# A change to a kernel

A Trainium2 kernel in raw Bass for eight cores. Each change is traced through the code before it is run; then its result is given, and at the end why.

## The inputs

From the reference program:

~~~python
kernel_name = 'mk_conv_preact_d4_conv_nhwc256_r4_4f69e1'
~~~

The reference program's inputs, by name, type and shape, before any split over the cores:

~~~text
x: float32 [2, 64, 64, 64]
L0_conv_kernel: float32 [3, 3, 2, 32, 64]
L0_conv_bias: float32 [64]
L1_conv_W: float32 [64, 64]
L2_conv_W: float32 [64, 64]
L3_conv_W_in: float32 [256, 64]
L3_conv_conv_w: float32 [128, 1, 4]
L3_conv_conv_b: float32 [128]
L3_conv_W_out: float32 [64, 128]
~~~

## The kernel

This version passes the check below. Parts that the changes do not touch are left out, as marked.

~~~python
from contextlib import ExitStack
import concourse.bass as bass
from concourse import mybir
F32 = mybir.dt.float32
F16 = mybir.dt.float16
U32 = mybir.dt.uint32
ALU = mybir.AluOpType
ACT = mybir.ActivationFunctionType
CORES = 8
B, IMG, C = 2, 64, 64
SHARES = CORES // B
T = IMG * IMG
HALVES = 2
HC = HALVES * C
HT = T // HALVES
HROWS = IMG // HALVES
QT = T // SHARES
SEAMS = SHARES
CTX = C // 2
LAYERS = 2
BANK = 512
CHUNKS = HT // BANK
TILES = T // 128
HTILES = HT // 128
DI = 128
TAPS = 4
GN_EPS = 1e-5
SIM_EPS = 1e-12
XN_SCALE = 256.0
P_SCALE = 2.0 ** 14
RELU_SCALE = P_SCALE ** 0.5 / XN_SCALE ** 2
T_SCALE = 16.0
EXPONENT = 0x7F800000
STEP_TILES = 4
GROUPS = T // BANK
PCOLS = STEP_TILES * BANK
COLUMNS = 2
QUAD = 32
QUADS = 128 // QUAD
def blocks_in_order():
    order = []
    for g in range(0, GROUPS, COLUMNS):
        own = range(g, g + COLUMNS)
        inner = [(a, q) for a in own for q in own if q <= a]
        if g:
            inner.sort(key=lambda block: block[0] == block[1])
            order += inner + [(a, q) for a in range(g + COLUMNS, GROUPS) for q in own]
        else:
            order += [(a, q) for q in own for a in range(q, CHUNKS)]
            order += [(a, q) for a in range(CHUNKS, GROUPS) for q in own]
    return order
BLOCKS = blocks_in_order()
STEPS = len(BLOCKS)
QUARTERED = [step for step, (a, g) in enumerate(BLOCKS) if a == g and COLUMNS <= g < GROUPS - COLUMNS]
TURNED = [step for step, (a, g) in enumerate(BLOCKS) if a != g or step in QUARTERED]
HALF_BANK = BANK // 2
HALF_TILES = STEP_TILES // 2
QUARTER = HALF_TILES * HALF_BANK
QUARTERED_COLS = PCOLS - QUARTER
AHEAD, MORE_AHEAD = 2, 3
TURN_LAG = 2
R_SLOTS, P_SLOTS, Q_SLOTS, TURN_SLOTS = 3, 4, 3, 4
PAIRS = (0, 2)
Y_BANKS, Z_BANKS = (4, 5), (6, 7)
PARTIALS = [(g, a) for g in range(0, GROUPS, COLUMNS) for a in range(g + COLUMNS, GROUPS)]
def is_turned(step):
    return step in TURNED
def columns_of(step, tile):
    return HALF_BANK if step in QUARTERED and tile < HALF_TILES else BANK
def tiles_of(weights, step, e):
    if step not in QUARTERED:
        return weights[:, e * 2 * BANK:(e + 1) * 2 * BANK].rearrange("p (z c n) -> p z c n", z=HALF_TILES, c=2)
    if e == 0:
        return weights[:, 0:QUARTER].rearrange("p (z c n) -> p z c n", z=HALF_TILES, c=1)
    return weights[:, QUARTER:QUARTERED_COLS].rearrange("p (c z n) -> p z c n", z=HALF_TILES, c=2)
def made_cols(step):
    return slice(0, QUARTERED_COLS if step in QUARTERED else PCOLS)
def turned_before(step):
    return sum(k < step for k in TURNED)
def similar_until(step):
    return min(step + AHEAD + (step >= MORE_AHEAD), STEPS - 1) + 1
def squared_by_dve(step):
    return step == 0
def steps_done(kind, layer, step, others=False):
    return sum((kind(i) != others) * (layer + (i <= step)) for i in range(STEPS))
def partial_of(step):
    a, g = BLOCKS[step]
    first = g - g % COLUMNS
    return PARTIALS.index((first, a)) if a >= first + COLUMNS else None
def sum_order():
    order = []
    for step in range(STEPS + TURN_LAG):
        if is_turned(step - TURN_LAG):
            a, g = BLOCKS[step - TURN_LAG]
            n = partial_of(step - TURN_LAG)
            order.append(("turned", step - TURN_LAG, ("y", a) if n is None else ("z", n)))
        if step < STEPS:
            order.append(("direct", step, ("y", BLOCKS[step][1])))
    return order
SUMS = sum_order()
FIRST_SUM = {to: (kind, step) for kind, step, to in reversed(SUMS)}
LAST_SUM = {to: (kind, step) for kind, step, to in SUMS}
EMPTIED = [[] for _ in range(STEPS)]
for kind, step, to in SUMS:
    if LAST_SUM[to] == (kind, step):
        EMPTIED[min(step + (TURN_LAG if kind == "turned" else 0) + 1, STEPS - 1)].append(to)
def group_of(to):
    return PARTIALS[to[1]][1] if to[0] == "z" else to[1]
LAST_TO = ("y", GROUPS - 1)
LAST_BANKS = (Y_BANKS[(GROUPS - 1) % len(Y_BANKS)], PAIRS[0])
LAST_ADDED = {group_of(to): to for added in EMPTIED for to in added}
FIRST_KEYS = {a: step for step, (a, g) in reversed(list(enumerate(BLOCKS)))}
FIRST_QUERIES = {g: step for step, (a, g) in reversed(list(enumerate(BLOCKS)))}
NORMED = (3, 2, 0, 1)
VALUES_ORDER = (3, 2, 0, 1)
SQUARED_BY_ACT = (slice(0, BANK), slice(BANK, 2 * BANK), slice(2 * BANK, 2 * BANK + BANK // 2))
SQUARED_BY_DVE = (slice(3 * BANK, HT), slice(2 * BANK + BANK // 2, 3 * BANK))
LOW_AHEAD_OF_POOL = 2
SPREAD_BANKS = (4, 5)
VBATCH = 4
VALUE_BATCHES = HTILES // VBATCH
ROWS = BANK // IMG
LEAD = TAPS
STRIP_ROWS = HROWS + 2
TAP_ROWS = {0: 0, 2: CTX, 1: 2 * CTX}
CENTRE_ROW = 3 * CTX
NORM_PACK = 4
LAST_ROW = (HTILES // NORM_PACK - 1) * HALVES
CONST_WIDTHS = (128, HC, 128, LAST_ROW + 32, SEAMS)
START_WARM = 13
STRIPS_SHARED = 2
PLACED_WIDTHS = (3 * C, LAYERS * HC, 1)
WARM_PRODUCTS = ((0, 8), (10, 3), (6, 8), (10, 12))
OWN = 4
PIECE = QT // OWN
def half_of(h):
    return slice(h * C, (h + 1) * C)
def chunk(n):
    return slice(n * BANK, (n + 1) * BANK)
SHARED_COLS = [chunk(n) for n in range(CHUNKS - 1)] + [
    slice(HT - BANK, HT - BANK // 2), slice(HT - BANK // 2, HT)]
WITHIN_HALVES = (slice(0, BANK // 2), slice(BANK // 2, BANK))
SPARE_BANK = 5
def conv_bank(n, within):
    return SPARE_BANK if n == CHUNKS - 1 and within.start >= BANK // 2 else n
def own_piece(n):
    return slice(n * PIECE, (n + 1) * PIECE)
def strip_part(n):
    return 0 if n == 0 else n * ROWS + 2, (n + 1) * ROWS + 2
STRIP_INNER = slice(1, IMG - 1)
STRIP_EDGES = (
# ... lines 152 to 156 left out
    def __init__(self, eng, sem):
        self.eng, self.sem, self.n = eng, sem, 0
    def link(self, ins):
        self.n += 1
        ins.then_inc(self.sem, 1)
        self.eng.wait_ge(self.sem, self.n)
def build(nc, x, x_strips, constants, placed_weights, w_in, dw_w, dw_b, w_out, out):
    with ExitStack() as ctx:
        def sb(name, shape, dt=F32):
            return ctx.enter_context(nc.sbuf_tensor(name, shape, dt))
        def sem(name):
            return ctx.enter_context(nc.semaphore(name))
        X = sb("X", [HC, HT])
        Xn = sb("Xn", [HC, HT])
        Hn, Hsq = sb("Hn", [HC, HT]), sb("Hsq", [HC, HT])
        XS = sb("XS", [128, T], F16)
        XR = sb("XR", [128, T], F16)
        consts = sb("consts", [128, sum(CONST_WIDTHS)])
        starts = [sum(CONST_WIDTHS[:i]) for i in range(len(CONST_WIDTHS))]
        ident, quad_mean, strip_mean, tile_rows, mask = (
            consts[:, a:a + n] for a, n in zip(starts, CONST_WIDTHS))
# ... lines 178 to 202 left out
        w_outT = sb("w_outT", [DI, C])
        bn = sb("bn", [HC, len(SHARED_COLS), 6])
        mv = sb("mv", [HC, 2])
        gmean = sb("gmean", [HC, 1])
# ... lines 207 to 218 left out
        TW = sb("TW", [128, HALVES, HTILES, C])
# ... lines 220 to 228 left out
        before = sb("before", [HC, TAPS - 1])
# ... lines 230 to 233 left out
        PS = ctx.enter_context(nc.psum_tensor("PS", [128, 8, BANK], F32))
        def value_sums(v):
            return PS[:, v, :].rearrange("p (k h d) -> p h k d", h=HALVES, d=C)
# ... lines 237 to 257 left out
        keys_moved = [sem(f"keys{i}_moved") for i in range(CHUNKS)]
        queries_moved = [None] + [sem(f"queries{i}_moved") for i in range(1, GROUPS)]
        t_ready, tw_ready = sem("t_ready"), sem("tw_ready")
        s_ready, relu_done, sq_done, whole_ready, quads_turned, pv_done, turned_used, x_added, y_used, z_used = (
            sem(n) for n in ("s_ready", "relu_done", "sq_done", "whole_ready", "quads_turned", "pv_done", "turned_used",
                             "x_added", "y_used", "z_used"))
        last_half_summed = sem("last_half_summed")
        turned = [sem(f"turned{i}") for i in range(TURN_SLOTS)]
        def wait_squared(eng, layer, step):
            if squared_by_dve(step):
                eng.wait_ge(whole_ready, steps_done(squared_by_dve, layer, step))
            else:
                eng.wait_ge(sq_done, steps_done(squared_by_dve, layer, step, others=True))
        def nth_turned(layer, step):
            return layer * len(TURNED) + turned_before(step)
        def wait_turned(eng, n):
            eng.wait_ge(turned[n % TURN_SLOTS], 16 * QUADS * (n // TURN_SLOTS + 1))
        def wait_weights_used(eng, layer, step):
            if is_turned(step):
                eng.wait_ge(quads_turned, nth_turned(layer, step) + 1)
            eng.wait_ge(pv_done, layer * STEPS + step + 1)
        def wait_summed(eng, layer, to):
            kind, step = LAST_SUM[to]
            if kind == "turned":
                eng.wait_ge(turned_used, nth_turned(layer, step) + 1)
            else:
                eng.wait_ge(pv_done, layer * STEPS + step + 1)
# ... lines 285 to 291 left out
        def _(sp):
# ... lines 293 to 295 left out
            for n in range(CHUNKS):
                first, end = strip_part(n)
                sp.dma_start(strips[:, :, first:end, :], x_strips[:, :, first:end, :]).then_inc(strip_loaded[n], 16)
                if n == 0:
                    sp.dma_start(placed[:], placed_weights).then_inc(placed_loaded, 16)
# ... lines 301 to 304 left out
            for layer in range(LAYERS):
                for i in range(1, CHUNKS):
                    own = chunk(i)
                    sp.wait_ge(lo_ready[0], layer * CHUNKS + i + 1)
                    sp.dma_start(XR[C:HC, own], XS[0:C, own]).then_inc(queries_moved[i], 16)
                    sp.dma_start(XR[0:C, own], XS[C:HC, own]).then_inc(queries_moved[i], 16)
                for i in range(CHUNKS):
                    cols = chunk(CHUNKS + i)
# ... lines 313 to 332 left out
        def _(pool):
# ... lines 334 to 347 left out
            nc.gpsimd.tensor_tensor(w_sq[:], w_diag, w_diag, ALU.mult).then_inc(wsq_ready, 1)
            rows = half_of(1)
            for layer in range(LAYERS):
                pool.wait_ge(lo_ready[0], layer * CHUNKS + LOW_AHEAD_OF_POOL)
                for i in range(CHUNKS):
# ... lines 353 to 357 left out
                    nc.gpsimd.tensor_tensor(XS[rows, at], Xn[rows, cols], XR[rows, at], ALU.subtract).then_inc(
                        lo_ready[1], 1)
            other = half_of(1)
            pool.wait_ge(norm_ready, LAYERS + 2)
            nc.gpsimd.tensor_scalar(before[other, :], X[other, HT - (TAPS - 1):HT], gmean[other, 0:1], rstd[other, 0:1],
                                    ALU.subtract, ALU.mult).then_inc(before_normed, 1)
            pool.wait_ge(before_normed, 1)
            nc.gpsimd.tensor_scalar(seq[0:C, 1:LEAD - 1], before[other, 1:TAPS - 1], mask[other, 0:1], None,
                                    ALU.mult).then_inc(before_ready, 1)
            nc.gpsimd.tensor_scalar(seq[C:2 * C, 1:LEAD], before[other, :], mask[other, 0:1], None,
                                    ALU.mult).then_inc(before_ready, 1)
        @block.scalar
        def _(act):
            def group_std(done):
                act.wait_ge(gmean_ready, done)
                nc.scalar.activation(dev2[:], PS[:, 6, 0:1], ACT.Square, bias=mv[:, 0:1], scale=-1.0).then_inc(dev2_ready, 1)
                act.wait_ge(gvar_ready, done)
                nc.scalar.activation(gstd[:], PS[:, 4, 0:1], ACT.Sqrt, bias=eps[:]).then_inc(std_ready, 1)
# ... lines 376 to 379 left out
            for n in range(CHUNKS):
                act.wait_ge(strip_loaded[n], 16)
                first, end = strip_part(n)
                for h in range(1 if n < STRIPS_SHARED else 0, HALVES):
                    part = strip[h][:, first:end, STRIP_INNER]
                    ins = nc.scalar.activation(part, part, ACT.Identity, bias=nshift[:], scale=rstd[:])
                ins.then_inc(strip_act_ready, 1)
            act.wait_ge(wstd_in, 1)
            nc.scalar.activation(w_pow[:], w_pow[:], ACT.Sqrt).then_inc(wstd_ready, 1)
            for layer in range(LAYERS):
                if layer == 1:
                    act.wait_ge(wtapsT_ready, 1)
                    nc.scalar.activation(w_taps[:].rearrange("p s d -> p (s d)"), PS[:, 3, 0:2 * DI], ACT.Copy)
                    nc.scalar.activation(gate_t[:], PS[0:C, 3, 2 * DI:3 * DI], ACT.Copy)
                    for half in (half_of(0), half_of(1)):
                        nc.scalar.activation(gate_hi[half, :], PS[0:C, 3, 2 * DI:3 * DI], ACT.Copy)
                    nc.scalar.activation(w_outT[:], PS[:, 3, 3 * DI:3 * DI + C], ACT.Copy).then_inc(w_last_ready, 1)
# ... lines 397 to 408 left out
                def high_part(i):
                    act.wait_ge(xn_ready, layer * CHUNKS + i + 1)
                    cols = chunk(i)
                    nc.scalar.activation(XS[0:C, cols], Xn[0:C, cols], ACT.Copy).then_inc(hi_ready[0], 1)
                    if i == 0:
                        nc.scalar.activation(XR[C:HC, cols], Xn[0:C, cols], ACT.Copy).then_inc(first_hi_crossed, 1)
                def relu(step, parts=range(2)):
                    at = layer * STEPS + step
                    if at >= R_SLOTS:
                        wait_squared(act, *divmod(at - R_SLOTS, STEPS))
                    for e in parts:
                        bank = PAIRS[(at * 2 + e) % len(PAIRS)]
                        act.wait_ge(s_ready, at * 2 + e + 1)
                        cols = columns_of(step, e * HALF_TILES)
                        nc.scalar.activation(tiles_of(Rr[at % R_SLOTS], step, e),
                                             PS[:, bank:bank + 2, 0:cols].rearrange("p z (c n) -> p z c n", n=HALF_BANK),
                                             ACT.Relu, scale=RELU_SCALE).then_inc(relu_done, 1)
                def square(step):
                    at = layer * STEPS + step
                    act.wait_ge(relu_done, at * 2 + 2)
                    if at >= P_SLOTS:
                        wait_weights_used(act, *divmod(at - P_SLOTS, STEPS))
                    cols = made_cols(step)
                    nc.scalar.activation(Pp[at % P_SLOTS][:, cols], Rr[at % R_SLOTS][:, cols], ACT.Square).then_inc(sq_done, 1)
# ... lines 433 to 437 left out
                for step in range(STEPS):
                    if step + 1 < STEPS:
                        relu(step + 1)
                    if not squared_by_dve(step):
                        square(step)
            group_std(LAYERS + 2)
            nc.scalar.activation(unread[:], eps[:], ACT.Silu)
            act.wait_ge(norm_ready, LAYERS + 2)
            own = half_of(0)
            for n in range(OWN):
                nc.scalar.activation(seq[C:2 * C, LEAD + n * PIECE:LEAD + (n + 1) * PIECE], X[own, own_piece(n)],
                                     ACT.Identity, bias=nshift[own, :], scale=rstd[own, :]).then_inc(seq_second_ready, 1)
            for n in range(OWN):
                act.wait_ge(uz_ready, n + 1)
# ... lines 452 to 455 left out
        def _(dve):
# ... lines 457 to 461 left out
            link(ins)
            def group_norm(done, mean_column=0, entries=len(SHARED_COLS)):
                nc.vector.bn_aggr(mv[:], bn[:, 0:entries, :].rearrange("p n s -> p (n s)")).then_inc(stats_ready, 1)
                dve.wait_ge(dev2_ready, done)
                nc.vector.tensor_copy(gmean[:], PS[:, 6, mean_column:mean_column + 1])
                dve.wait_ge(std_ready, done)
                nc.vector.reciprocal(rstd0[:], gstd[:])
                link(nc.vector.tensor_scalar(gvar[:], PS[:, 4, 0:1], GN_EPS, None, ALU.add))
                nc.vector.scalar_tensor_tensor(out=newton[:], in0=rstd0[:], scalar=rstd0[:, 0:1], in1=gvar[:],
                                               op0=ALU.mult, op1=ALU.mult)
                nc.vector.tensor_scalar(rhalf[:], rstd0[:], -0.5, None, ALU.mult)
                link(nc.vector.scalar_tensor_tensor(out=mhalf[:], in0=gmean[:], scalar=0.5, in1=rstd0[:],
                                                    op0=ALU.mult, op1=ALU.mult))
# ... lines 475 to 478 left out
            def normalised(out_, in_, rows):
                return nc.vector.tensor_scalar(out_, in_, gmean[rows, 0:1], rstd[rows, 0:1], ALU.subtract, ALU.mult)
            def normalise_strips(n):
                dve.wait_ge(strip_loaded[n], 16)
                first, end = strip_part(n)
                if n < STRIPS_SHARED:
                    part = strip[0][:, first:end, STRIP_INNER]
                    normalised(part, part, slice(0, HC))
                for rows, edge in STRIP_EDGES:
                    part = strips[rows, :, first:end, edge]
                    ins = normalised(part, part, rows)
                ins.then_inc(strip_dve_ready, 1)
            def add_conv(n, cols):
                within = slice(cols.start - n * BANK, cols.stop - n * BANK)
                nc.vector.scalar_tensor_tensor(out=X[:, cols], in0=PS[:, conv_bank(n, within), within],
                                               scalar=conv_bias, in1=X[:, cols], op0=ALU.add,
                                               op1=ALU.add).then_inc(x_updated, 1)
            def scale_value_weights():
                flat = "p l n -> p (l n)"
                dve.wait_ge(wnorm_ready, 1)
                nc.vector.tensor_scalar(w_pow[:].rearrange(flat), PS[:, 4, 0:LAYERS * HC], 1e-30, None,
                                        ALU.max).then_inc(wstd_in, 1)
                dve.wait_ge(wstd_ready, 1)
                bits = w_pow[:].rearrange(flat).bitcast(U32)
                link(nc.vector.tensor_scalar(bits, bits, EXPONENT, None, ALU.bitwise_and))
                mirrored = w_sq[:].rearrange(flat).bitcast(U32)
                link(nc.vector.tensor_scalar(mirrored, bits, EXPONENT, None, ALU.bitwise_xor))
                nc.vector.scalar_tensor_tensor(out=w_scaled[:], in0=w_diag, scalar=T_SCALE / 2, in1=w_sq[:],
                                               op0=ALU.mult, op1=ALU.mult).then_inc(wscaled_ready, 1)
            def output_scales():
                dve.wait_ge(wscaled_ready, 1)
                for l in range(LAYERS):
                    ins = nc.vector.scalar_tensor_tensor(out=w_sq[:, l, :], in0=w_pow[:, l, :],
                                                         scalar=1.0 / (T_SCALE * P_SCALE), in1=ident,
                                                         op0=ALU.mult, op1=ALU.mult)
                link(ins)
                link(nc.vector.tensor_reduce(out=y_unscale[:], in_=w_sq[:], axis=mybir.AxisListType.X, op=ALU.add))
            def last_weights():
                dve.wait_ge(ssm_w_loaded, 16 * 4)
                for i in range(TAPS):
                    ins = nc.vector.tensor_scalar(w_taps_nat[:, i, :], w_in_nat[:, 0, :], dw[:, TAPS - 1 - i:TAPS - i], None,
                                                  ALU.mult)
                ins.then_inc(wtaps_ready, 1)
                gate = w_in_nat[:, 1, :]
                link(nc.vector.scalar_tensor_tensor(out=gate_abs[:], in0=gate, scalar=-1.0, in1=gate, op0=ALU.mult,
                                                    op1=ALU.max))
                link(nc.vector.tensor_reduce(out=gate_max[:], in_=gate_abs[:], axis=mybir.AxisListType.X, op=ALU.max))
                link(nc.vector.tensor_scalar(gate_pow[:], gate_max[:], 1e-30, None, ALU.max))
                bits = gate_pow[:].bitcast(U32)
                link(nc.vector.tensor_scalar(bits, bits, EXPONENT, None, ALU.bitwise_and))
                link(nc.vector.reciprocal(gate_inv[:], gate_pow[:]))
                nc.vector.tensor_scalar(gate_unscale[:], gate_pow[:], 1.0 / (T_SCALE * XN_SCALE), None, ALU.mult)
                nc.vector.tensor_scalar(gate_nat[:], gate, gate_inv[:, 0:1], T_SCALE, ALU.mult, ALU.mult).then_inc(
                    wgate_ready, 1)
            def split_gate():
                dve.wait_ge(w_last_ready, 1)
                for half in (half_of(0), half_of(1)):
                    nc.vector.tensor_tensor(gate_lo[half, :], gate_t[:], gate_hi[0:C, :], ALU.subtract).then_inc(
                        gate_lo_ready, 1)
# ... lines 538 to 551 left out
            for layer in range(LAYERS):
                group_norm(layer + 2)
                dve.wait_ge(norm_ready, layer + 2)
                for n, i in enumerate(NORMED):
                    if n == CHUNKS - 1:
                        dve.wait_ge(n2_ready, layer + 1)
                        nc.vector.tensor_scalar(n2[:], PS[:, 7, 0:128], SIM_EPS, None, ALU.max).then_inc(n2max_ready, 1)
                    normalised(Hn[:, chunk(i)], X[:, chunk(i)], slice(0, HC)).then_inc(h_ready, 1)
                    if n < len(SQUARED_BY_DVE):
                        cols = SQUARED_BY_DVE[n]
                        dve.wait_ge(h_ready, layer * len(NORMED) + n + 1)
                        nc.vector.tensor_tensor(Hsq[:, cols], Hn[:, cols], Hn[:, cols], ALU.mult).then_inc(hsq_dve_ready, 1)
                dve.wait_ge(nrm_ready, layer + 1)
# ... lines 565 to 570 left out
                def unit_vectors(i):
                    dve.wait_ge(bc_ready, layer * CHUNKS + i + 1)
                    cols = chunk(i)
                    nc.vector.tensor_tensor(Xn[:, cols], PS[:, SPREAD_BANKS[i % 2], :], Hn[:, cols], ALU.mult).then_inc(
                        xn_ready, 1)
                def low_part(i):
                    rows, cols = half_of(0), chunk(i)
                    dve.wait_ge(hi_ready[0], layer * CHUNKS + i + 1)
                    nc.vector.tensor_tensor(XS[C:HC, cols], Xn[rows, cols], XS[rows, cols], ALU.subtract).then_inc(
                        lo_ready[0], 1)
                    if i == 0:
                        dve.wait_ge(lo_ready[0], layer * CHUNKS + 1)
                        nc.vector.tensor_copy(XR[rows, cols], XS[C:HC, cols]).then_inc(first_lo_crossed, 1)
# ... lines 584 to 589 left out
                def turn_quads(step):
                    at, n = layer * STEPS + step, nth_turned(layer, step)
                    wait_squared(dve, layer, step)
                    if n >= Q_SLOTS:
                        wait_turned(dve, n - Q_SLOTS)
                    tiles, first = (HALF_TILES, QUARTER) if step in QUARTERED else (STEP_TILES, 0)
                    squares = tiles * tiles * 128
                    nc.vector.transpose(
                        Pq[n % Q_SLOTS][:, 0:squares].rearrange("p (b j k r) -> p k j b r", b=QUADS, j=tiles, k=tiles),
                        Pp[at % P_SLOTS][:, first:first + squares].rearrange("p (k j r b) -> p k j b r", k=tiles, j=tiles,
                                                                             b=QUADS)
                    ).then_inc(quads_turned, 1)
                def whole_square(step):
                    at = layer * STEPS + step
                    dve.wait_ge(relu_done, at * 2 + 2)
                    if at >= P_SLOTS:
                        wait_weights_used(dve, *divmod(at - P_SLOTS, STEPS))
                    cols = made_cols(step)
                    relu = Rr[at % R_SLOTS][:, cols]
                    nc.vector.tensor_tensor(Pp[at % P_SLOTS][:, cols], relu, relu, ALU.mult).then_inc(whole_ready, 1)
                def add_to_image(group, bank, freed, part, within=slice(0, BANK)):
                    nonlocal added
                    first = group % CHUNKS * BANK
                    rows, cols = half_of(group // CHUNKS), slice(first + within.start, first + within.stop)
                    dve.wait_ge(x_added, added)
                    ins = nc.vector.scalar_tensor_tensor(
                        out=X[rows, cols], in0=PS[part * C:(part + 1) * C, bank, within],
                        scalar=y_unscale[rows, layer:layer + 1], in1=X[rows, cols], op0=ALU.mult, op1=ALU.add)
                    ins.then_inc(x_added, 1)
                    added += 1
                    if part and freed is not None:
                        dve.wait_ge(x_added, added)
                        dve.sem_inc(freed, 1)
                def add_sums(group):
                    wait_summed(dve, layer, ("y", group))
                    for part in range(2):
                        add_to_image(group, Y_BANKS[group % len(Y_BANKS)], y_used, part)
                def add_partial(n):
                    wait_summed(dve, layer, ("z", n))
                    for part in range(2):
                        add_to_image(PARTIALS[n][1], Z_BANKS[n % len(Z_BANKS)], z_used, part)
                def statistics(n):
                    return nc.vector.bn_stats(bn[:, n, :], X[:, SHARED_COLS[n]])
                def add_last_halves():
                    for n, within in enumerate(WITHIN_HALVES):
                        if n == 0:
                            dve.wait_ge(last_half_summed, layer + 1)
                        else:
                            dve.wait_ge(turned_used, (layer + 1) * len(TURNED))
                        for part in range(2):
                            add_to_image(GROUPS - 1, LAST_BANKS[n], y_used if n else None, part, within)
                        dve.wait_ge(x_added, added)
                        ins = statistics(CHUNKS - 1 + n)
                    return ins
                for step in range(STEPS):
                    if squared_by_dve(step):
                        whole_square(step)
                    if is_turned(step):
                        turn_quads(step)
                    if (layer, step) == (0, 1):
                        output_scales()
                    if (layer, step) == (0, 16):
                        last_weights()
                    if (layer, step) == (1, 6):
                        split_gate()
                    for to in EMPTIED[step]:
                        group = group_of(to)
                        if to == LAST_TO:
                            link(add_last_halves())
                            continue
                        if to[0] == "z":
                            add_partial(to[1])
                        else:
                            add_sums(group)
                        if group >= CHUNKS and LAST_ADDED[group] == to:
                            dve.wait_ge(x_added, added)
                            statistics(group - CHUNKS)
            group_norm(LAYERS + 2)
            dve.wait_ge(norm_ready, LAYERS + 2)
            own = half_of(0)
            for n in range(OWN):
                at = LEAD - 1 + n * PIECE
                normalised(seq[0:C, at:at + PIECE], X[own, own_piece(n)], own).then_inc(seq_first_ready, 1)
            for n in range(OWN):
                tokens = seq[0:C, LEAD - 1 + n * PIECE:LEAD - 1 + (n + 1) * PIECE]
                dve.wait_ge(seq_first_ready, n + 1)
                nc.vector.tensor_scalar(Hs[0:C, own_piece(n)], tokens, XN_SCALE, None, ALU.mult).then_inc(h_hi_ready, 1)
                dve.wait_ge(h_hi_ready, n + 1)
                nc.vector.scalar_tensor_tensor(out=Hs[C:2 * C, own_piece(n)], in0=tokens, scalar=XN_SCALE,
                                               in1=Hs[0:C, own_piece(n)], op0=ALU.mult, op1=ALU.subtract).then_inc(
                    h_lo_ready, 1)
            def into_image(n):
                dve.wait_ge(o_ready, n + 1)
                nc.vector.tensor_tensor(X[own, own_piece(n)], PS[0:C, 4 + n, 0:PIECE], X[own, own_piece(n)],
                                        ALU.add).then_inc(x_final, 1)
            for n in range(OWN):
# ... lines 686 to 692 left out
        def _(pe):
            mm = nc.tensor.matmul
            def keep_warm(products):
                for _ in range(products):
                    mm(PS[:, 7, 0:128], ones[:], ones[:], start=True, stop=True)
            def group_means(done, means=quad_mean):
                keep_warm(WARM_PRODUCTS[done - 1][0])
                pe.wait_ge(stats_ready, done)
                ins = mm(PS[:, 6, 0:1], quad_mean, mv[:, 0:1], start=True, stop=True)
                if means is not quad_mean:
                    ins = mm(PS[:, 6, 1:2], means, mv[:, 0:1], start=True, stop=True)
                ins.then_inc(gmean_ready, 1)
                mm(PS[:, 4, 0:1], means, mv[:, 1:2], start=True, stop=False)
                pe.wait_ge(dev2_ready, done)
                mm(PS[:, 4, 0:1], means, dev2[:], start=False, stop=True).then_inc(gvar_ready, 1)
                keep_warm(WARM_PRODUCTS[done - 1][1])
# ... lines 709 to 713 left out
            for n in range(CHUNKS):
# ... lines 715 to 720 left out
                def operand(h, ky, cols):
                    first = n * ROWS + ky + cols.start // IMG
                    return strip[h][:, first:first + (cols.stop - cols.start) // IMG, :].rearrange("p r w -> p (r w)")
                def taps(h, ky, cols, weights, start=False, stop=False):
                    return mm(PS[half_of(h), conv_bank(n, cols), cols], weights, operand(h, ky, cols), start=start, stop=stop)
                for cols in [slice(0, BANK)] if n < CHUNKS - 1 else WITHIN_HALVES:
                    touched = slice(max(beside.start, cols.start), min(beside.stop, cols.stop))
                    untouched = slice(max(rest.start, cols.start), min(rest.stop, cols.stop))
                    for h in range(HALVES):
                        taps(h, 1, cols, conv_w[:, 1, :], start=True)
# ... lines 731 to 744 left out
            def transpose_last_weights():
                pe.wait_ge(wtaps_ready, 1)
                for s in range(2):
                    nc.tensor.transpose(PS[:, 3, s * DI:(s + 1) * DI],
                                        w_taps_nat[:, 2 * s:2 * s + 2, :].rearrange("d t c -> d (t c)"), ident)
                pe.wait_ge(wgate_ready, 1)
                nc.tensor.transpose(PS[0:C, 3, 2 * DI:3 * DI], gate_nat[:], ident)
                nc.tensor.transpose(PS[:, 3, 3 * DI:3 * DI + C], w_out_nat[:], ident[0:C, 0:C]).then_inc(
                    wtapsT_ready, 1)
            for layer in range(LAYERS):
# ... lines 755 to 757 left out
                def values(v):
                    for i in range(VBATCH):
                        k = v * VBATCH + i
                        ins = mm(PS[:, v, i * HC:(i + 1) * HC],
                                 Hn[:, k * 128:(k + 1) * 128], w_scaled[:, layer, :], start=True, stop=True)
                    ins.then_inc(t_ready, 1)
                def spread(i):
                    if i >= 2:
                        pe.wait_ge(xn_ready, layer * CHUNKS + i - 1)
                    for k in range(STEP_TILES):
                        ins = mm(PS[:, SPREAD_BANKS[i % 2], k * 128:(k + 1) * 128], row_of[:, i * STEP_TILES + k, :], inv[:],
                                 start=True, stop=True)
                    ins.then_inc(bc_ready, 1)
# ... lines 771 to 774 left out
                def wait_normed(v):
                    pe.wait_ge(h_ready, layer * len(NORMED) + NORMED.index(v) + 1)
                def squared_norms(cols, start=False, stop=False):
                    for k in range(cols.start // 128, cols.stop // 128):
                        at = LAST_ROW - k // NORM_PACK * HALVES
                        rows = slice(k % NORM_PACK * 32, (k % NORM_PACK + 1) * 32)
                        ins = mm(PS[rows, 7, 0:128], tile_rows[:, at:at + 32], Hsq[:, k * 128:(k + 1) * 128],
                                 start=start, stop=stop)
                    return ins
# ... lines 784 to 788 left out
                for n in range(2):
                    pe.wait_ge(hsq_ready, layer * len(SQUARED_BY_ACT) + n + 1)
                    squared_norms(SQUARED_BY_ACT[n], start=(n == 0))
                pe.wait_ge(hsq_dve_ready, layer * len(SQUARED_BY_DVE) + 1)
                squared_norms(SQUARED_BY_DVE[0])
                pe.wait_ge(hsq_ready, (layer + 1) * len(SQUARED_BY_ACT))
                squared_norms(SQUARED_BY_ACT[2], stop=True)
                pe.wait_ge(hsq_dve_ready, (layer + 1) * len(SQUARED_BY_DVE))
                squared_norms(SQUARED_BY_DVE[1], stop=True).then_inc(n2_ready, 1)
                for v in other_values:
# ... lines 799 to 803 left out
                def similarities(step):
                    a, g = BLOCKS[step]
                    at = layer * STEPS + step
                    if step == FIRST_KEYS[a]:
                        half, i = divmod(a, CHUNKS)
                        pe.wait_ge(lo_ready[half], layer * CHUNKS + i + 1)
                        if half == 1:
                            pe.wait_ge(keys_moved[i], (layer + 1) * 16)
                    if step == FIRST_QUERIES[g]:
                        if g == 0:
                            pe.wait_ge(first_hi_crossed, layer + 1)
                            pe.wait_ge(first_lo_crossed, layer + 1)
                        else:
                            pe.wait_ge(queries_moved[g], (layer + 1) * (32 if g < CHUNKS else 16))
                    for jj in range(STEP_TILES):
                        pair = at * 2 + jj // 2
                        bank = PAIRS[pair % len(PAIRS)] + jj % 2
                        if jj % 2 == 0 and step * 2 + jj // 2 >= len(PAIRS):
                            pe.wait_ge(relu_done, pair - len(PAIRS) + 1)
                        if step == 0 and jj == 0:
                            pe.wait_ge(tw_ready, (layer + 1) * VALUE_BATCHES)
                        j = a * STEP_TILES + jj
                        keys, cols = XS[:, j * 128:(j + 1) * 128], columns_of(step, jj)
                        queries = slice(g * BANK, g * BANK + cols)
                        mm(PS[:, bank, 0:cols], keys, XS[:, queries], start=True, stop=False)
                        ins = mm(PS[:, bank, 0:cols], keys, XR[:, queries], start=False, stop=True)
                        if jj % 2 == 1:
                            ins.then_inc(s_ready, 1)
                def values_of(group, tile):
                    return divmod(group * STEP_TILES + tile, HTILES)
                def wait_bank(kind, step, to):
                    if FIRST_SUM[to] != (kind, step):
                        return
                    if to[0] == "z":
                        n = layer * len(PARTIALS) + to[1]
                        if n >= len(Z_BANKS):
                            pe.wait_ge(z_used, n - len(Z_BANKS) + 1)
                    else:
                        n = layer * GROUPS + to[1]
                        if n >= len(Y_BANKS):
                            pe.wait_ge(y_used, n - len(Y_BANKS) + 1)
                def weighted_sums(step):
                    a, g = BLOCKS[step]
                    at, to = layer * STEPS + step, ("y", g)
                    wait_squared(pe, layer, step)
                    if step == 0:
                        pe.wait_ge(xn_ready, (layer + 1) * CHUNKS)
                    wait_bank("direct", step, to)
                    first, last = FIRST_SUM[to] == ("direct", step), LAST_SUM[to] == ("direct", step)
                    for nth, jj in enumerate([2, 3, 0, 1] if step in QUARTERED else range(STEP_TILES)):
                        half, tile = values_of(a, jj)
                        sums = PS[half_of(jj % 2), Y_BANKS[g % len(Y_BANKS)], 0:columns_of(step, jj)]
                        ins = mm(sums.rearrange("p (c n) -> p c n", n=HALF_BANK), TW[:, half, tile, :],
                                 tiles_of(Pp[at % P_SLOTS], step, jj // HALF_TILES)[:, jj % HALF_TILES], start=(first and nth < 2),
                                 stop=(last and nth >= STEP_TILES - 2))
                    ins.then_inc(pv_done, 1)
                def turned_sums(step):
                    a, g = BLOCKS[step]
                    n, partial = nth_turned(layer, step), partial_of(step)
                    to = ("y", a) if partial is None else ("z", partial)
                    bank = Y_BANKS[a % len(Y_BANKS)] if partial is None else Z_BANKS[partial % len(Z_BANKS)]
                    wait_turned(pe, n)
                    wait_bank("turned", step, to)
                    first, last = FIRST_SUM[to] == ("turned", step), LAST_SUM[to] == ("turned", step)
                    tiles = HALF_TILES if step in QUARTERED else STEP_TILES
                    cols = slice(BANK - tiles * 128, BANK)
                    for jj in range(tiles):
                        half, tile = values_of(g, jj)
                        keys = Pt[n % TURN_SLOTS][:, 0:tiles * tiles * 128].rearrange(
                            "p (q j k r) -> p j k q r", q=QUADS, j=tiles, r=QUAD)[:, jj]
                        ins = mm(PS[half_of(jj % 2), bank, cols].rearrange("p (k q r) -> p k q r", q=QUADS, r=QUAD),
                                 TW[:, half, tile, :], keys, start=(first and jj < 2), stop=(last and jj >= tiles - 2))
                    ins.then_inc(turned_used, 1)
                def last_sums():
                    turned_step, step = STEPS - 1 - TURN_LAG, STEPS - 1
                    n, at = nth_turned(layer, turned_step), layer * STEPS + step
                    wait_bank("turned", turned_step, LAST_TO)
                    wait_squared(pe, layer, step)
                    pe.wait_ge(relu_done, (layer + 1) * STEPS * 2)
                    for bank, cols in zip(LAST_BANKS, WITHIN_HALVES):
                        for jj in range(STEP_TILES):
                            half, tile = values_of(BLOCKS[step][0], jj)
                            ins = mm(PS[half_of(jj % 2), bank, cols], TW[:, half, tile, :],
                                     Pp[at % P_SLOTS][:, jj * BANK + cols.start:jj * BANK + cols.stop], start=(jj < 2),
                                     stop=False)
                    ins.then_inc(pv_done, 1)
                    wait_turned(pe, n)
                    tiles = BANK // HALVES // 128
                    for half_bank, (bank, cols) in enumerate(zip(LAST_BANKS, WITHIN_HALVES)):
                        for jj in range(STEP_TILES):
                            half, tile = values_of(BLOCKS[turned_step][1], jj)
                            keys = Pt[n % TURN_SLOTS].rearrange(
                                "p (q j k r) -> p j k q r", q=QUADS, j=STEP_TILES, r=QUAD)[:, jj]
                            ins = mm(PS[half_of(jj % 2), bank, cols].rearrange("p (k q r) -> p k q r", q=QUADS, r=QUAD),
                                     TW[:, half, tile, :], keys[:, half_bank * tiles:(half_bank + 1) * tiles],
                                     start=False, stop=(jj >= STEP_TILES - 2))
                        ins.then_inc(turned_used if half_bank else last_half_summed, 1)
                for step in range(STEPS - 1):
                    for similar in range(similar_until(step - 1) if step else 0, similar_until(step)):
                        similarities(similar)
                    if is_turned(step - TURN_LAG):
                        turned_sums(step - TURN_LAG)
                    weighted_sums(step)
                last_sums()
                pe.wait_ge(z_used, (layer + 1) * len(PARTIALS))
            group_means(LAYERS + 2)
            pe.wait_ge(w_last_ready, 1)
            pe.wait_ge(gate_lo_ready, 2)
            pe.wait_ge(before_ready, 2)
            def out_product(n):
                pe.wait_ge(gated_ready, n + 1)
                mm(PS[0:C, 4 + n, 0:PIECE], w_outT[:], Yg[n], start=True, stop=True).then_inc(o_ready, 1)
            for n in range(OWN):
                pe.wait_ge(seq_first_ready, n + 1)
                pe.wait_ge(seq_second_ready, n + 1)
                at = LEAD - 1 + n * PIECE
                for s in range(2):
                    mm(PS[:, n, 0:PIECE], w_taps[:, s, :], seq[:, at - 2 * s:at - 2 * s + PIECE], start=(s == 0),
                       stop=(s == 1))
                pe.wait_ge(h_lo_ready, n + 1)
                mm(PS[:, n, PIECE:2 * PIECE], gate_hi[:], Hs[:, own_piece(n)], start=True, stop=False)
                mm(PS[:, n, PIECE:2 * PIECE], gate_lo[:], Hs[:, own_piece(n)], start=False, stop=True).then_inc(uz_ready, 1)
                if n >= 2:
                    out_product(n - 2)
            for n in range(OWN - 2, OWN):
                out_product(n)
_WEIGHTS = ['L3_conv_W_in', 'L3_conv_conv_w', 'L3_conv_conv_b', 'L3_conv_W_out']
def kernel(**inputs):
    import numpy as _np
    import concourse.bacc as _bacc
    from concourse import mybir as _mybir
    from concourse.bass_utils import run_bass_kernel_spmd as _run
    x = _np.asarray(inputs["x"])
    turn = IMG // SHARES
    weights = {f"in_{name}_dram": _np.ascontiguousarray(inputs[name]) for name in _WEIGHTS}
    group_of = _np.arange(HC) % C // 2
    strip_group = _np.concatenate([_np.arange(CTX)] * 3 + [_np.arange(CTX, C)]) // 2
    fixed = [_np.eye(128, dtype=x.dtype)]
    fixed += [((group_of[:, None] == to[None, :]) / 4).astype(x.dtype) for to in (group_of, strip_group)]
    fixed += [(_np.arange(HC)[:, None] // C + LAST_ROW == _np.arange(LAST_ROW + 32)[None, :]).astype(x.dtype)]
    conv_k, conv_b, *sim_w = (_np.asarray(inputs[name]) for name in (
        "L0_conv_kernel", "L0_conv_bias", "L1_conv_W", "L2_conv_W"))
# ... lines 946 to 952 left out
    for l, w in enumerate(sim_w):
        for h in range(HALVES):
            diagonal[half_of(h), l, half_of(h)] = w
    bias = _np.concatenate([conv_b] * HALVES)[:, None]
    placed = _np.concatenate([taps.reshape(128, -1), diagonal.reshape(HC, -1), bias], axis=1).astype(x.dtype)
    cores = []
    for core in range(CORES):
# ... lines 960 to 976 left out
    args = [nc.dram_tensor(name, a.shape, _mybir.dt.from_np(a.dtype), kind="ExternalInput").ap()
            for name, a in cores[0].items()]
    args.append(nc.dram_tensor("out_0_dram", (C, QT), _mybir.dt.float32, kind="ExternalOutput").ap())
# ... lines 980 to 984 left out
~~~

## The check

Each version is built for the chip and then run in the instruction-level simulator with its race detector on. The run must end, and the outputs must be finite and agree with the reference within bounds. A version can fail by a data race, a semaphore race, a deadlock, NaN or inf, wrong values, a read of memory that it has not written, or a refusal by the build. The simulator fills memory that was never written with NaN and refuses most reads of bytes that still belong to an earlier tile.

## Change 1, to the kernel above

~~~diff
--- before.py
+++ after.py
@@ -37,6 +37,7 @@
 COLUMNS = 2
 QUAD = 32
 QUADS = 128 // QUAD
+LATER_GROUPS = {2: (6, 7, 4, 5), 4: (7, 6), 6: ()}
 def blocks_in_order():
     order = []
     for g in range(0, GROUPS, COLUMNS):
@@ -44,7 +45,7 @@
         inner = [(a, q) for a in own for q in own if q <= a]
         if g:
             inner.sort(key=lambda block: block[0] == block[1])
-            order += inner + [(a, q) for a in range(g + COLUMNS, GROUPS) for q in own]
+            order += inner + [(a, q) for a in LATER_GROUPS[g] for q in own]
         else:
             order += [(a, q) for q in own for a in range(q, CHUNKS)]
             order += [(a, q) for a in range(CHUNKS, GROUPS) for q in own]
@@ -61,8 +62,9 @@
 TURN_LAG = 2
 R_SLOTS, P_SLOTS, Q_SLOTS, TURN_SLOTS = 3, 4, 3, 4
 PAIRS = (0, 2)
-Y_BANKS, Z_BANKS = (4, 5), (6, 7)
-PARTIALS = [(g, a) for g in range(0, GROUPS, COLUMNS) for a in range(g + COLUMNS, GROUPS)]
+PARTIALS = [(0, a) for a in range(COLUMNS, GROUPS)] + [(2, 6), (2, 7), (4, 7)]
+Y_BANKS = (4, 5, 4, 5, 6, 7, 4, 5)
+Z_BANKS = (6, 7, 6, 7, 6, 7, 6, 7, 5)
 def is_turned(step):
     return step in TURNED
 def columns_of(step, tile):
@@ -86,7 +88,7 @@
 def partial_of(step):
     a, g = BLOCKS[step]
     first = g - g % COLUMNS
-    return PARTIALS.index((first, a)) if a >= first + COLUMNS else None
+    return PARTIALS.index((first, a)) if (first, a) in PARTIALS else None
 def sum_order():
     order = []
     for step in range(STEPS + TURN_LAG):
@@ -107,8 +109,14 @@
 def group_of(to):
     return PARTIALS[to[1]][1] if to[0] == "z" else to[1]
 LAST_TO = ("y", GROUPS - 1)
-LAST_BANKS = (Y_BANKS[(GROUPS - 1) % len(Y_BANKS)], PAIRS[0])
+LAST_BANKS = (Y_BANKS[GROUPS - 1], PAIRS[0])
 LAST_ADDED = {group_of(to): to for added in EMPTIED for to in added}
+def bank_of(to):
+    return (Z_BANKS if to[0] == "z" else Y_BANKS)[to[1]]
+def bank_user_before(to):
+    earlier = [other for other in FIRST_SUM if bank_of(other) == bank_of(to) and
+               SUMS.index((*FIRST_SUM[other], other)) < SUMS.index((*FIRST_SUM[to], to))]
+    return max(earlier, key=lambda other: SUMS.index((*FIRST_SUM[other], other)), default=None)
 FIRST_KEYS = {a: step for step, (a, g) in reversed(list(enumerate(BLOCKS)))}
 FIRST_QUERIES = {g: step for step, (a, g) in reversed(list(enumerate(BLOCKS)))}
 NORMED = (3, 2, 0, 1)
@@ -623,11 +631,11 @@
                 def add_sums(group):
                     wait_summed(dve, layer, ("y", group))
                     for part in range(2):
-                        add_to_image(group, Y_BANKS[group % len(Y_BANKS)], y_used, part)
+                        add_to_image(group, Y_BANKS[group], y_used, part)
                 def add_partial(n):
                     wait_summed(dve, layer, ("z", n))
                     for part in range(2):
-                        add_to_image(PARTIALS[n][1], Z_BANKS[n % len(Z_BANKS)], z_used, part)
+                        add_to_image(PARTIALS[n][1], Z_BANKS[n], z_used, part)
                 def statistics(n):
                     return nc.vector.bn_stats(bn[:, n, :], X[:, SHARED_COLS[n]])
                 def add_last_halves():
@@ -834,14 +842,13 @@
                 def wait_bank(kind, step, to):
                     if FIRST_SUM[to] != (kind, step):
                         return
-                    if to[0] == "z":
-                        n = layer * len(PARTIALS) + to[1]
-                        if n >= len(Z_BANKS):
-                            pe.wait_ge(z_used, n - len(Z_BANKS) + 1)
-                    else:
-                        n = layer * GROUPS + to[1]
-                        if n >= len(Y_BANKS):
-                            pe.wait_ge(y_used, n - len(Y_BANKS) + 1)
+                    earlier = bank_user_before(to)
+                    if earlier is not None:
+                        kind, n = earlier
+                        pe.wait_ge(*((z_used, layer * len(PARTIALS) + n + 1) if kind == "z" else
+                                     (y_used, layer * GROUPS + n + 1)))
+                    elif layer:
+                        pe.wait_ge(y_used, layer * GROUPS)
                 def weighted_sums(step):
                     a, g = BLOCKS[step]
                     at, to = layer * STEPS + step, ("y", g)
@@ -852,7 +859,7 @@
                     first, last = FIRST_SUM[to] == ("direct", step), LAST_SUM[to] == ("direct", step)
                     for nth, jj in enumerate([2, 3, 0, 1] if step in QUARTERED else range(STEP_TILES)):
                         half, tile = values_of(a, jj)
-                        sums = PS[half_of(jj % 2), Y_BANKS[g % len(Y_BANKS)], 0:columns_of(step, jj)]
+                        sums = PS[half_of(jj % 2), Y_BANKS[g], 0:columns_of(step, jj)]
                         ins = mm(sums.rearrange("p (c n) -> p c n", n=HALF_BANK), TW[:, half, tile, :],
                                  tiles_of(Pp[at % P_SLOTS], step, jj // HALF_TILES)[:, jj % HALF_TILES], start=(first and nth < 2),
                                  stop=(last and nth >= STEP_TILES - 2))
@@ -861,7 +868,7 @@
                     a, g = BLOCKS[step]
                     n, partial = nth_turned(layer, step), partial_of(step)
                     to = ("y", a) if partial is None else ("z", partial)
-                    bank = Y_BANKS[a % len(Y_BANKS)] if partial is None else Z_BANKS[partial % len(Z_BANKS)]
+                    bank = bank_of(to)
                     wait_turned(pe, n)
                     wait_bank("turned", step, to)
                     first, last = FIRST_SUM[to] == ("turned", step), LAST_SUM[to] == ("turned", step)
@@ -905,7 +912,7 @@
                         turned_sums(step - TURN_LAG)
                     weighted_sums(step)
                 last_sums()
-                pe.wait_ge(z_used, (layer + 1) * len(PARTIALS))
+                pe.wait_ge(y_used, layer * GROUPS + Y_BANKS.index(7) + 1)
             group_means(LAYERS + 2)
             pe.wait_ge(w_last_ready, 1)
             pe.wait_ge(gate_lo_ready, 2)
~~~

### Trace

1. Hunks in order.
- `LATER_GROUPS` is new and sets the order of `a` in the passes g=2, 4 and 6.
- `PARTIALS` shrinks to nine entries. `Y_BANKS` and `Z_BANKS` become per-sum tables of PSUM banks 4 to 7.
- `partial_of` tests membership. `LAST_BANKS` is still (5, 0). `bank_of` and `bank_user_before` are new.
- `add_sums` and `add_partial` index the tables directly.
- `wait_bank` waits on the previous user of the bank through `y_used` or `z_used`.
- `weighted_sums` and `turned_sums` take their banks from the tables.
- The end-of-layer wait on PE moves from `z_used` to `y_used`.

2. Block list.
- Steps 0-14 are unchanged: (0,0),(1,0),(2,0),(3,0),(1,1),(2,1),(3,1),(4,0),(4,1),(5,0),(5,1),(6,0),(6,1),(7,0),(7,1).
- Steps 15-17 are (3,2),(2,2),(3,3).
- Steps 18-25 are (6,2),(6,3),(7,2),(7,3),(4,2),(4,3),(5,2),(5,3).
- Steps 26-28 are (5,4),(4,4),(5,5). Steps 29-32 are (7,4),(7,5),(6,4),(6,5).
- Steps 33-35 are (7,6),(6,6),(7,7).

The total is 36 and every unordered pair appears once, so no product is lost. `QUARTERED` is still 16, 17, 27, 28, and the unturned steps are still 0, 4, 34, 35. Slot arithmetic for Rr, Pp, Pq and Pt depends only on those numbers and does not move.

3. Are keys or queries read earlier than their moves? `FIRST_KEYS` for all eight groups lies in steps 0-13, unchanged. `FIRST_QUERIES` is 15, 17, 26, 28, 33, 35 for groups 2 to 7, and each has its `queries_moved[g]` wait. Closed.

4. Targets of turned sums. The turned block of step k runs on PE at step k+2, ahead of that step's direct block, except in `last_sums`, where it comes behind. (4,2) gives first=2 and (2,4) is not in `PARTIALS`, so it goes to y4; (4,3) does too. (5,2),(5,3) go to y5. (6,2),(6,3) go to z6 and (7,2),(7,3) to z7. (7,4),(7,5) go to z8. (6,4),(6,5) go to y6. Each lands in the image group of its `a`, since `turned_sums` and `sum_order` use the same `partial_of`.

5. Lifetimes on PE, first to last sum:
- Bank 4: y0 at 0-13, y2 at 15-24, y6 at 33-34.
- Bank 5: y1 at 3-14, y3 at 17-25, z8 at 31-32, y7 at 35.
- Bank 6: z0 at 4-7, z2 at 9-10, z4 at 13-14, z6 at 20-21, y4 at 24-31.
- Bank 7: z1 at 5-8, z3 at 11-12, z5 at 15-16, z7 at 22-23, y5 at 26-32.

No two users of a bank overlap, so no second start flag clears the written bits of an open sum. The Trainium skill (PSUM page) describes that clearing over a bank's quadrants.

6. Does the first sum of each new long user cover all 512 columns with start? y4 opens with turned (4,2), tiles=4, cols 0:512. y5 opens with turned (5,2), also full. y6 opens with turned (6,4), full. `start=(first and jj < 2)` covers partitions 0-63 and 64-127. The quartered blocks 27 and 28 come later and only accumulate. y7 is opened by `last_sums` with `start=(jj < 2)` in both halves. The closing sums, direct 31, 32 and 34, are full width with stop. Closed.

7. Order of DVE adds, from `EMPTIED`: z0@8, z1@9, z2@11, z3@13, y0@14, z4@15, y1@15, z5@17, z6@22, z7@24, y2@25, y3@26, y4@32, z8@33, y5@33, y6@35, y7@35. The y adds come in order 0..7 and the z adds in order 0..8. Therefore `y_used >= layer*8+n+1` and `z_used >= layer*9+n+1` mean exactly sum n. The increment follows `dve.wait_ge(x_added, added)`, so both reads have completed, not merely been issued.

8. `bank_user_before`: entries of `SUMS` are `(kind, step, to)`, and `(*FIRST_SUM[other], other)` has that shape, so `index` finds them. Samples: y4 gives z6, wait `z_used>=7`; y5 gives z7, `z_used>=8`; z8 gives y3, `y_used>=4`; y6 gives y2, `y_used>=3`; y7 gives z8, `z_used>=9`. Rebinding `kind` in `wait_bank` comes after its only other use.

9. Could these waits deadlock?
- PE at 24 waits for z6, added at DVE step 22. That needs `turned_used` of step 19, issued at PE 21, and `turn_quads(22)`, which PE 24 needs anyway.
- PE at 26 waits for z7 at DVE 24, which needs PE 23.
- PE at 31 waits for y3 at DVE 26, which needs `pv_done` of 25.
- `last_sums` waits for z8 at DVE 33. That needs turned 30, done at PE 32, plus `turn_quads(33)`, whose squares come from ACT. ACT first runs `relu(34)`, and PE issued `similarities(34)` at step 31.
- y5, behind z8, needs PE 32 only.
- Early ones: PE 9 needs z0 at DVE 8, PE 11 z1 at 9, PE 13 z2 at 11, PE 15 z3 at 13 and y0 at 14, PE 17 y1 at 15, PE 20 z4, PE 22 z5 at 17.

Every DVE add depends on earlier PE steps. The SP lines that move turned quads are partly left out; their indices are unchanged.

10. Layer boundary. In layer 1, y0, y1, z0 and z1 have no earlier user and wait for `y_used>=8`. That is raised after the second half of y7, the last of all layer-0 PSUM adds on DVE, so it covers all four banks. It does not wait on a layer-1 event.

11. The replaced wait at the layer end: `Y_BANKS.index(7)` is 5, so PE waits for `y_used >= layer*8+6`, which is y5. Is that enough for `keep_warm`, which writes bank 7? The last reader of bank 7 is y5's add, so yes. Banks 6 and 4 are written by `group_means` only after `stats_ready`, which comes from `bn_aggr` behind `link(add_last_halves())`; y4, y6, z8 and y7 have completed by then through the `x_added` waits. Lines 755-757 are left out and are not guessed at; the printed call after layer 1 is covered, with value 14.

12. `LAST_BANKS` (5, 0): bank 0 is guarded by `relu_done` for all steps, and bank 5 by `z_used>=9`. The DVE reader uses the same tuple.

13. Statistics. `LAST_ADDED` is y4, y5, y6, y7 for groups 4-7. Chunk 0 statistics run at DVE 32, after y4 and long after y0@14. Chunk 1 runs at 33 after y5, with z3@13 and y1@15 earlier. Chunk 2 runs at 35 after y6; z0, y2, z4 and z6 are earlier. Chunk 3 comes after y7, with z5, z7, z8, z1 and y3 all earlier. Each is preceded by `dve.wait_ge(x_added, added)`. Scale is `y_unscale` for all, so merging z into y keeps the value up to fp32 rounding.

14. Weighing. No fault was found. The riskiest new access is y7's first product in bank 5 right after z8 is read there; `wait_bank("turned", turned_step, LAST_TO)` closes it with `z_used>=layer*9+9`. Second is `keep_warm` on bank 7, closed by the new `y_used` wait. The forecast is that the version passes.

Verdict before the run: it passes the check (chance of passing: 94 in 100).

### Result

The version passed the check.

## Why change 1 passed

A near version failed with a data race:

~~~text
PsumBankConflict: PSUM bank conflict (core 0): PE WRITE(PS) and the earlier DVE READ(PS) both use PSUM bank 7, partitions 0-31, and nothing orders them: the earlier instruction is DVE instruction #148 and engine PE is only synchronized with DVE instructions through #147.
[cut]
~~~

From that version to this one:

~~~diff
--- before.py
+++ after.py
@@ -913,5 +913,5 @@
                     weighted_sums(step)
                 last_sums()
-                pe.wait_ge(z_used, (layer + 1) * len(PARTIALS))
+                pe.wait_ge(y_used, layer * GROUPS + Y_BANKS.index(7) + 1)
             group_means(LAYERS + 2)
             pe.wait_ge(w_last_ready, 1)
~~~

The most fragile place is the layer end. Bank 7 is written there by `keep_warm`, which `group_means` calls before `pe.wait_ge(stats_ready, done)`. In the kernel before the change, partials were the only step sums in bank 7, so `z_used >= (layer + 1) * len(PARTIALS)` covered its last reader.

The new tables end that. `Y_BANKS = (4, 5, 4, 5, 6, 7, 4, 5)` puts y5 in bank 7, while the ninth partial, z8, sits in bank 5. On DVE both fall due at step 33, z8 first: its last sum is turned step 30, which stands in `SUMS` just before direct step 32, the last of y5. A PE that waits for nine counts of `z_used` has therefore seen z8's adds but not y5's.

The near version kept that wait. Its message has PE writing bank 7, ordered only through DVE #147 while #148 reads the bank. The pair is likely a `keep_warm` product and y5's first `add_to_image`. The new line waits for `layer * 8 + 5 + 1`, so 6 in layer 0 and 14 in layer 1. That count is raised after both parts of y5, behind `dve.wait_ge(x_added, added)`.

The deciding rule is the PSUM page's: two engines on one bank and quadrant at once collide, reads included. The message applies it.

The trace in hindsight. The forecast was right. Step 11 decided it: it took `Y_BANKS.index(7)` as 5, named y5's add as the last reader of bank 7, and matched that to `keep_warm`. Step 7 supplied the order z8 then y5 at DVE step 33, which is why the old wait fell short. Step 14 ranked this access second, behind y7 in bank 5; the near run shows it was a real edge. Step 9 left the partly unprinted SP moves open and step 11 left lines 755-757 open; the simulator pass shows no deadlock or race reported there, and says nothing about the chip.

To carry over. When PSUM sums are reassigned to banks, find for every later writer of a bank, warm-up matmuls included, the last sum now read from it, and check that the wait counts that sum and not the last one of the old kind.
